# Attention score operands re-staged per head pair, with zero-padded full-depth stationary tiles and four slots

A Trainium2 kernel in raw Bass, reviewed for correctness before it was run.

## The reference

~~~python
import numpy as np
import jax
import jax.numpy as jnp
def _softmax(x, axis=-1):
    return jax.nn.softmax(x, axis=axis)
def _gelu(x):
    return jax.nn.gelu(x, approximate=True)
def _silu(x):
    return jax.nn.silu(x)
def _sigmoid(x):
    return jax.nn.sigmoid(x)
def _layernorm(x, axis=-1, eps=1e-05):
    m = jnp.mean(x, axis=axis, keepdims=True)
    v = jnp.var(x, axis=axis, keepdims=True)
    return (x - m) / jnp.sqrt(v + eps)
def _scatter_add(tgt, idx, src, axis=0):
    return tgt.at[idx].add(src)
def _segment_sum(src, seg, n):
    return jax.ops.segment_sum(src, seg, n)
kernel_name = 'mk_seq_postln_d1_jaxref_r4_720aa2'
def setup_inputs(seed: int=0):
    np.random.seed(seed)
    _w = jnp.asarray
    def _L0_attn_setup():
        import math
        import jax, jax.numpy as jnp
        import numpy as np
        def _expmap0(u):
            u0 = u[..., :1]
            us = u[..., 1:]
            mink = -u0 * u0 + jnp.sum(us * us, axis=-1, keepdims=True)
            nomin = jnp.sqrt(jnp.maximum(mink, 1e-08))
            r = jnp.sinh(nomin) * u / nomin
            space = r[..., 1:]
            time = jnp.sqrt(1.0 + jnp.sum(space * space, axis=-1, keepdims=True))
            return jnp.concatenate([time, space], axis=-1)
        key = jax.random.key(seed)
        B, T, E, H = (2, 256, 256, 16)
        ks = jax.random.split(key, 8)
        s = 0.02
        return {'x': jax.random.normal(ks[0], (B, T, E), jnp.float32), 'Wqkv': jax.random.normal(ks[1], (3 * E, E), jnp.float32) * s, 'bqkv': jnp.zeros((3 * E,), jnp.float32), 'Wout': jax.random.normal(ks[2], (E, E), jnp.float32) * s, 'bout': jnp.zeros((E,), jnp.float32), 'Wimp': jax.random.normal(ks[3], (1, E), jnp.float32) * s, 'bimp': jnp.zeros((1,), jnp.float32), 'Walpha': jax.random.normal(ks[4], (H, E), jnp.float32) * s, 'balpha': jnp.zeros((H,), jnp.float32), 'spike_threshold': jnp.asarray(0.5, jnp.float32), 'log_k': jnp.full((H,), 0.54, jnp.float32), 'qk_scale': jnp.asarray(0.1, jnp.float32)}
    _L0_attn_in = _L0_attn_setup()
    def _L0_ffn_setup():
        import jax, jax.numpy as jnp
        import numpy as np
        B, S, D, H, E, F, K = (2, 256, 256, 16, 8, 1024, 2)
        EPS = 1e-05
        def _layernorm(x, g, b):
            mu = jnp.mean(x, axis=-1, keepdims=True)
            var = jnp.mean(jnp.square(x - mu), axis=-1, keepdims=True)
            return (x - mu) * jax.lax.rsqrt(var + EPS) * g + b
        key = jax.random.key(seed)
        ks = jax.random.split(key, 12)
        w = lambda k, shape: jax.random.normal(k, shape, dtype=jnp.float32) * 0.02
        return {'x': jax.random.normal(ks[0], (B, S, D), dtype=jnp.float32), 'ln1_g': jnp.ones((D,), jnp.float32), 'ln1_b': jnp.zeros((D,), jnp.float32), 'ln2_g': jnp.ones((D,), jnp.float32), 'ln2_b': jnp.zeros((D,), jnp.float32), 'Wq': w(ks[1], (D, D)), 'Wk': w(ks[2], (D, D)), 'Wv': w(ks[3], (D, D)), 'Wo': w(ks[4], (D, D)), 'Wg': w(ks[5], (D, E)), 'W1': w(ks[6], (E, D, F)), 'b1': jnp.zeros((E, F), jnp.float32), 'W2': w(ks[7], (E, F, D)), 'b2': jnp.zeros((E, D), jnp.float32)}
    _L0_ffn_in = _L0_ffn_setup()
    _d = {'L0_attn_x': _L0_attn_in['x'], 'L0_attn_Wqkv': _L0_attn_in['Wqkv'], 'L0_attn_bqkv': _L0_attn_in['bqkv'], 'L0_attn_Wout': _L0_attn_in['Wout'], 'L0_attn_bout': _L0_attn_in['bout'], 'L0_attn_Wimp': _L0_attn_in['Wimp'], 'L0_attn_bimp': _L0_attn_in['bimp'], 'L0_attn_Walpha': _L0_attn_in['Walpha'], 'L0_attn_balpha': _L0_attn_in['balpha'], 'L0_attn_spike_threshold': _L0_attn_in['spike_threshold'], 'L0_attn_log_k': _L0_attn_in['log_k'], 'L0_attn_qk_scale': _L0_attn_in['qk_scale'], 'L0_ffn_ln1_g': _L0_ffn_in['ln1_g'], 'L0_ffn_ln1_b': _L0_ffn_in['ln1_b'], 'L0_ffn_ln2_g': _L0_ffn_in['ln2_g'], 'L0_ffn_ln2_b': _L0_ffn_in['ln2_b'], 'L0_ffn_Wq': _L0_ffn_in['Wq'], 'L0_ffn_Wk': _L0_ffn_in['Wk'], 'L0_ffn_Wv': _L0_ffn_in['Wv'], 'L0_ffn_Wo': _L0_ffn_in['Wo'], 'L0_ffn_Wg': _L0_ffn_in['Wg'], 'L0_ffn_W1': _L0_ffn_in['W1'], 'L0_ffn_b1': _L0_ffn_in['b1'], 'L0_ffn_W2': _L0_ffn_in['W2'], 'L0_ffn_b2': _L0_ffn_in['b2']}
    _x0 = _d['L0_attn_x']
    _d['L0_attn_x'] = jax.random.normal(jax.random.fold_in(jax.random.key(seed), 1), (8, 512, 256), dtype=_x0.dtype)
    del _x0
    return _d
def reference(L0_attn_x, L0_attn_Wqkv, L0_attn_bqkv, L0_attn_Wout, L0_attn_bout, L0_attn_Wimp, L0_attn_bimp, L0_attn_Walpha, L0_attn_balpha, L0_attn_spike_threshold, L0_attn_log_k, L0_attn_qk_scale, L0_ffn_ln1_g, L0_ffn_ln1_b, L0_ffn_ln2_g, L0_ffn_ln2_b, L0_ffn_Wq, L0_ffn_Wk, L0_ffn_Wv, L0_ffn_Wo, L0_ffn_Wg, L0_ffn_W1, L0_ffn_b1, L0_ffn_W2, L0_ffn_b2):
    def _L0_attn_ref(x, Wqkv, bqkv, Wout, bout, Wimp, bimp, Walpha, balpha, spike_threshold, log_k, qk_scale):
        import math
        import jax, jax.numpy as jnp
        import numpy as np
        def _expmap0(u):
            u0 = u[..., :1]
            us = u[..., 1:]
            mink = -u0 * u0 + jnp.sum(us * us, axis=-1, keepdims=True)
            nomin = jnp.sqrt(jnp.maximum(mink, 1e-08))
            r = jnp.sinh(nomin) * u / nomin
            space = r[..., 1:]
            time = jnp.sqrt(1.0 + jnp.sum(space * space, axis=-1, keepdims=True))
            return jnp.concatenate([time, space], axis=-1)
        B, T, C = x.shape
        H = log_k.shape[0]
        D = C // H
        importance = jax.nn.sigmoid(x @ Wimp.T + bimp)
        spikes = (importance > spike_threshold).astype(x.dtype)
        spike_mask = spikes.reshape(B, 1, T, 1)
        alpha = jax.nn.sigmoid(x @ Walpha.T + balpha)
        alpha = jnp.transpose(alpha, (0, 2, 1))[..., None]
        qkv = (x @ Wqkv.T + bqkv).reshape(B, T, 3, H, D)
        q = jnp.transpose(qkv[:, :, 0], (0, 2, 1, 3))
        k = jnp.transpose(qkv[:, :, 1], (0, 2, 1, 3))
        v = jnp.transpose(qkv[:, :, 2], (0, 2, 1, 3))
        scores_euclid = jnp.einsum('bhtd,bhsd->bhts', q, k) / math.sqrt(D)
        safe_scale = jax.nn.sigmoid(qk_scale) * 1.5
        qn = q / jnp.maximum(jnp.linalg.norm(q, axis=-1, keepdims=True), 1e-12) * safe_scale
        kn = k / jnp.maximum(jnp.linalg.norm(k, axis=-1, keepdims=True), 1e-12) * safe_scale
        q_hyp = _expmap0(qn)
        k_hyp = _expmap0(kn)
        inner = -jnp.einsum('bhti,bhsi->bhts', q_hyp[..., :1], k_hyp[..., :1]) + jnp.einsum('bhtd,bhsd->bhts', q_hyp[..., 1:], k_hyp[..., 1:])
        curv_k = (jax.nn.softplus(log_k) + 1e-06).reshape(1, H, 1, 1)
        mdot = jnp.maximum(-inner, 1.0 + 1e-06)
        dist = jnp.arccosh(mdot)
        scores_hyper = -(dist * dist) / curv_k
        scores = (1.0 - alpha) * scores_euclid + alpha * scores_hyper
        causal = jnp.tril(jnp.ones((T, T), bool))
        scores = jnp.where(causal[None, None], scores, -jnp.inf)
        attn = jax.nn.softmax(scores, axis=-1) * spike_mask
        y = jnp.einsum('bhts,bhsd->bhtd', attn, v)
        y = jnp.transpose(y, (0, 2, 1, 3)).reshape(B, T, C)
        return y @ Wout.T + bout
    def _L0_ffn_ref(x, ln1_g, ln1_b, ln2_g, ln2_b, Wq, Wk, Wv, Wo, Wg, W1, b1, W2, b2):
        import jax, jax.numpy as jnp
        import numpy as np
        B, S, D, H, E, F, K = (2, 256, 256, 16, 8, 1024, 2)
        EPS = 1e-05
        def _layernorm(x, g, b):
            mu = jnp.mean(x, axis=-1, keepdims=True)
            var = jnp.mean(jnp.square(x - mu), axis=-1, keepdims=True)
            return (x - mu) * jax.lax.rsqrt(var + EPS) * g + b
        Bb, Ss, Dd = x.shape
        Dh = Dd // H
        h = _layernorm(x, ln1_g, ln1_b)
        q = (h @ Wq).reshape(Bb, Ss, H, Dh)
        k = (h @ Wk).reshape(Bb, Ss, H, Dh)
        v = (h @ Wv).reshape(Bb, Ss, H, Dh)
        scores = jnp.einsum('bqhd,bkhd->bhqk', q, k) / jnp.sqrt(jnp.float32(Dh))
        attn = jax.nn.softmax(scores, axis=-1)
        ctx = jnp.einsum('bhqk,bkhd->bqhd', attn, v).reshape(Bb, Ss, Dd)
        x = x + ctx @ Wo
        m = _layernorm(x, ln2_g, ln2_b)
        xt = m.reshape(-1, Dd)
        T = xt.shape[0]
        probs = jax.nn.softmax(xt @ Wg, axis=-1)
        wts, idx = jax.lax.top_k(probs, K)
        wts = wts / jnp.sum(wts, axis=-1, keepdims=True)
        h1 = jax.nn.gelu(jnp.einsum('td,edf->etf', xt, W1) + b1[:, None, :])
        ye = jnp.einsum('etf,efd->etd', h1, W2) + b2[:, None, :]
        sel = ye[idx, jnp.arange(T)[:, None], :]
        moe_out = jnp.sum(wts[..., None] * sel, axis=1).reshape(Bb, Ss, Dd)
        return x + moe_out
    x = L0_attn_x
    x = _layernorm(x + _L0_attn_ref(x, L0_attn_Wqkv, L0_attn_bqkv, L0_attn_Wout, L0_attn_bout, L0_attn_Wimp, L0_attn_bimp, L0_attn_Walpha, L0_attn_balpha, L0_attn_spike_threshold, L0_attn_log_k, L0_attn_qk_scale), axis=-1)
    x = _layernorm(x + _L0_ffn_ref(x, L0_ffn_ln1_g, L0_ffn_ln1_b, L0_ffn_ln2_g, L0_ffn_ln2_b, L0_ffn_Wq, L0_ffn_Wk, L0_ffn_Wv, L0_ffn_Wo, L0_ffn_Wg, L0_ffn_W1, L0_ffn_b1, L0_ffn_W2, L0_ffn_b2), axis=-1)
    return x
_drawn_inputs = setup_inputs
def setup_inputs(seed=0):
    import zlib
    import numpy as np
    out = dict(_drawn_inputs(seed))
    spreads = {'L0_attn_bqkv': (0.0, 0.336),
     'L0_attn_bout': (0.0, 0.1),
     'L0_attn_balpha': (0.0, 0.8),
     'L0_attn_log_k': (0.5400000214576721, 0.6),
     'L0_ffn_ln1_g': (1.0, 0.6),
     'L0_ffn_ln1_b': (0.0, 0.8),
     'L0_ffn_ln2_g': (1.0, 0.6),
     'L0_ffn_ln2_b': (0.0, 1.568),
     'L0_ffn_b1': (0.0, 0.621),
     'L0_ffn_b2': (0.0, 0.62)}
    factors = {'L0_attn_Wqkv': 6.058,
     'L0_attn_Wimp': 3.079,
     'L0_attn_Walpha': 8.0,
     'L0_ffn_Wq': 8.0,
     'L0_ffn_Wk': 8.0,
     'L0_ffn_Wv': 5.623,
     'L0_ffn_Wo': 5.742}
    for name, (base, spread) in spreads.items():
        noise = np.random.default_rng([zlib.crc32(name.encode()), seed]).standard_normal(out[name].shape)
        drawn = base * np.exp(spread * noise) if base else spread * noise
        out[name] = jnp.asarray(drawn.astype(out[name].dtype))
    for name, factor in factors.items():
        out[name] = (out[name] * factor).astype(out[name].dtype)
    return out
~~~

## The kernel before

This version passed the check below.

Parts that the change does not touch are left out, as marked.

~~~python
from contextlib import ExitStack
from math import factorial, log
import concourse.bass as bass
from concourse import mybir
ALU = mybir.AluOpType
ACT = mybir.ActivationFunctionType
AX = mybir.AxisListType
F32 = mybir.dt.float32
F16 = mybir.dt.float16
BF16 = mybir.dt.bfloat16
P = 128
EPS = 1e-5
MASKED = 1e30
LOG_OFFSET = 0.92431640625
LOG_GAIN = 0.0015895932404133247
CUBIC_LIN = -410.5611091772769
CUBIC_GAIN = -0.0022214880475452344
CUBIC_BASE = 7.643709854001822
LOG_FLOOR = log(LOG_GAIN * (1.0 + 1e-6 + LOG_OFFSET))
SINH = [1.0 / factorial(2 * k + 1) for k in range(8)]
def build(nc, a, out):
    x_d = a["L0_attn_x"]
    B, T, C = x_d.shape
    H = a["L0_attn_log_k"].shape[0]
    D = C // H
    E, _, F = a["L0_ffn_W1"].shape
    NT = T // P
    N = B * NT
    CH = C // P
    FC = F // P
    HPC = H // CH
    G = 4
    NG = H // G
    R3 = 3 * D
    QKW = 2 * C
    VAI = C + H + 1
    WCOL = QKW + VAI
    W = [P * (i + 1) for i in range(NT)]
    OFF = {3: 0, 2: 512, 0: 896, 1: 1024}
    SW = sum(W)
    REGIONS = [[3], [2, 0], [1]]
# ... lines 42 to 44 left out
    ROWS = 2 * P
    SLOTS = N + E - 1
    x2_d = nc.dram_tensor("x2_scratch", [B, P, NT, C], F32, kind="Internal").ap()
    BLOCKS = 2 * SLOTS
    SCALE = 128.0
    PER_E = CH * F
    PIECE = F
    WPIECES = 2 * E * PER_E // PIECE
    wp_d = nc.dram_tensor("weight_planes", [4, P, E * PER_E], F16, kind="Internal").ap()
    xm_d = nc.dram_tensor("rows_scratch", [N, P, C], F32, kind="Internal").ap()
    yr_d = nc.dram_tensor("results_scratch", [2 * N + BLOCKS, P, C], F32, kind="Internal").ap()
    with ExitStack() as top:
        def sem(name):
            return top.enter_context(nc.semaphore(name))
        def sb(ctx, name, shape, dt=F32):
            return ctx.enter_context(nc.sbuf_tensor(name, shape, dt))
        X = sb(top, "X", [P, N, C])
        ident = sb(top, "ident", [P, P])
        identb = sb(top, "identb", [P, P], BF16)
        epsc = sb(top, "epsc", [P, 1])
        mis = top.enter_context(nc.psum_tensor("misc", [P, 512], F32))
        setup_pool = sem("setup_pool")
        passed = sem("passed")
        with ExitStack() as ctx:
            SUB = 4
            GROUPS = B * NG
            HEADS = B * H
            PERIOD = SUB * H
            STGS = 3
            NPT = 5
            NXL = 3
            NYZ = 5
            SHIFT = 64.0
            KEEP = 1700
            POS = {0: (0, 0), 1: (512, 0), 3: (896, 384), 2: (1024, 0)}
            WT = sb(ctx, "WT", [P, CH, WCOL])
            WOT = sb(ctx, "WOT", [P, CH, C])
            mask = sb(ctx, "mask", [P, P], BF16)
            identh = sb(ctx, "identh", [P, P], F16)
            shiftc = sb(ctx, "shiftc", [P, P], F16)
            bias = sb(ctx, "bias", [P, WCOL])
            bout = sb(ctx, "bout", [P, C])
# ... lines 87 to 89 left out
            XI = sb(ctx, "XI", [P, NT, C])
            XR = sb(ctx, "XRa", [P, NT, C])
            xT = sb(ctx, "xT", [P, CH, T])
            QK = sb(ctx, "QK", [P, NT, QKW])
            SQ = sb(ctx, "SQ", [P, NT, 2 * H, D])
            HY = SQ
            QE = XI
            AI = sb(ctx, "AI", [P, 2, NT, H + 1])
            st = sb(ctx, "st", [P, 10, NT * 2 * H])
            stat = sb(ctx, "stat", [P, NT, 5 * H])
            root = stat
            gsc = sb(ctx, "gsc", [P, 2, 2, NT, H])
            spk = sb(ctx, "spk", [P, 3, NT])
            QF = sb(ctx, "QFa", [P, 2, T])
            HI = sb(ctx, "HI", [P, 2, T], F16)
            LO = sb(ctx, "LO", [P, 2, T], F16)
            STG = sb(ctx, "STG", [P, STGS, 4, 2, T], F16)
            VS = sb(ctx, "VSa", [P, 2, NT, H, 32])
            XL = sb(ctx, "XL", [P, NXL, SW])
            YZ = sb(ctx, "YZ", [P, NYZ, SW])
            PT = sb(ctx, "PTa", [P, NPT, SW])
            DG = sb(ctx, "DG", [P, 2, NT, P], F16)
            mn = sb(ctx, "mn", [P, 2, NT])
            yT = sb(ctx, "yTa", [P, T])
            Y = sb(ctx, "Y", [P, 2, NT, C])
            YT = xT
# ... lines 116 to 120 left out
            mP = [ctx.enter_context(nc.psum_tensor(f"mP{i}", [P, 512], F32)) for i in range(2)]
            SeP = [ctx.enter_context(nc.psum_tensor(f"SeP{i}", [P, 512], F32)) for i in range(2)]
            tP = [ctx.enter_context(nc.psum_tensor(f"tPa{i}", [P, 512], F32)) for i in range(2)]
            avP = ctx.enter_context(nc.psum_tensor("avP", [P, 512], F32))
            planes_d = nc.dram_tensor("planes_a_scratch", [2, 2, 4 * CH, P, T], F16, kind="Internal").ap()
            WL = PT[:, :, :].rearrange("p g w -> p (g w)")
            WQR = WL[:, 0:6 * C].rearrange("p (r c) -> p r c", r=6)
            WOR = WL[:, 6 * C:8 * C].rearrange("p (r c) -> p r c", r=2)
            WAR = WL[:, 8 * C:9 * C]
# ... lines 130 to 138 left out
            with nc.Block() as block:
# ... lines 140 to 157 left out
                    act.wait_ge(sc_one, 2)
                    act.activation(st[:, 4, 0:H], st[:, 3, 0:H], ACT.Ln).then_inc(sc_ln, 1)
                @block.gpsimd
                def _(pool):
                    pool.memset(ident[:, :], 0.0).then_inc(setup_pool, 1)
                    pool.memset(mask[:, :], 0.0).then_inc(setup_pool, 1)
                    pool.memset(epsc[:, :], EPS).then_inc(setup_pool, 1)
                    pool.memset(shiftc[:, :], -SHIFT).then_inc(setup_pool, 1)
                    pool.memset(VS[:, :, :, :, :].rearrange("p s i h d -> p (s i h d)"), 0.0).then_inc(setup_pool, 1)
                    pool.wait_ge(setup_pool, 5)
                    for par in range(2):
                        pool.memset(STG[64 * par + 32:64 * par + 64, :, 2, :, :], 1.0).then_inc(setup_pool, 1)
                        pool.wait_ge(setup_pool, 6 + 2 * par)
                        pool.memset(STG[64 * par + 32:64 * par + 64, :, 3, :, :], -LOG_OFFSET).then_inc(setup_pool, 1)
                        pool.wait_ge(setup_pool, 7 + 2 * par)
                    pool.memset(VS[:, :, :, :, :].rearrange("p s i h d -> p (s i h) d")[:, :, D:D + 1], 1.0).then_inc(setup_pool, 1)
                    pool.affine_select(out=ident[:, :], in_=ident[:, :], compare_op=ALU.not_equal, fill=1.0,
                                       base=0, pattern=[[-1, P]], channel_multiplier=1).then_inc(setup_pool, 1)
                    pool.affine_select(out=mask[:, :], in_=mask[:, :], compare_op=ALU.is_ge, fill=MASKED,
                                       base=0, pattern=[[-1, P]], channel_multiplier=1).then_inc(setup_pool, 1)
                    pool.wait_ge(setup_pool, 12)
                    pool.tensor_copy(identb[:, :], ident[:, :]).then_inc(setup_pool, 1)
                    pool.tensor_scalar(identh[:, :], ident[:, :], 1.0 / SHIFT, 0.0, ALU.mult, ALU.add).then_inc(setup_pool, 1)
                @block.tensor
                def _(pe):
                    pe.wait_ge(setup_pool, 14)
                    pe.wait_ge(a_w_loaded, 64)
                    n = 0
                    for r in range(8):
                        src = WQR[:, r, :] if r < 6 else WOR[:, r - 6, :]
                        if n >= 1:
                            pe.wait_ge(wt_free, n)
                        for k in range(CH):
                            mm = pe.transpose(mis[:, k * P:(k + 1) * P], src[:, k * P:(k + 1) * P], ident[:, :])
                        mm.then_inc(wt_full, 1)
# ... lines 193 to 199 left out
                def _(dve):
# ... lines 201 to 220 left out
                    for r in range(8):
                        dve.wait_ge(wt_full, r + 1)
                        dst = WT[:, :, r * P:(r + 1) * P] if r < 6 else WOT[:, :, (r - 6) * P:(r - 5) * P]
                        dve.tensor_copy(dst, mis[:, 0:C].rearrange("p (k c) -> p k c", k=CH)).then_inc(wt_free, 1)
                    dve.wait_ge(wt_full, 9)
                    dve.tensor_copy(WT[:, :, 3 * C:WCOL],
# ... lines 227 to 243 left out
            pl_stored = [sem(f"pl_stored_a{i}") for i in range(2)]
            staged = [sem(f"stage_full{i}") for i in range(STGS)]
            m_full = sem("m_full")
            ln_ready = sem("ln_ready")
# ... lines 248 to 250 left out
            hyp_ready = sem("hyp_ready")
            se_full = sem("se_full")
            comb_ready = sem("comb_ready")
            dg_ready = sem("dg_ready")
# ... lines 255 to 265 left out
            PIECES = [("x", 0, -72), ("x", 1, -69), ("q", 0, -66), ("q", 1, -63), ("q", 2, -60), ("q", 3, -57), ("a", 0, -54),
# ... lines 267 to 269 left out
            UNIT = {"e": 0, "k": CH, "h": 2 * CH}
            BEGIN = -84
            END = PERIOD * (B - 1) + 160
            def at_batch(n, offset):
                d = n - offset
                return d // PERIOD if d % PERIOD == 0 and 0 <= d // PERIOD < B else None
            def at_group(n, offset):
                d = n - offset
                return d // (SUB * G) if d % (SUB * G) == 0 and 0 <= d // (SUB * G) < GROUPS else None
            def at_norm(n, early, late):
                b = at_batch(n, late)
                if b is not None and b + 3 < B:
                    return b
                b = at_batch(n, early)
                return b if b is not None and b + 3 >= B else None
            nth = {}
            units = {}
            for n in range(BEGIN, END):
                for kind, i, offset in PIECES:
                    b = at_batch(n, offset)
                    if b is not None:
                        nth[kind, i, b] = len(nth)
# ... lines 292 to 294 left out
            def pieces(n, delay, kinds):
                return [(kind, i, at_batch(n - delay, offset)) for kind, i, offset in PIECES
                        if kind in kinds and at_batch(n - delay, offset) is not None]
            with nc.Block() as block:
                @block.sync
                def _(sp):
                    for n in range(BEGIN, END):
# ... lines 302 to 305 left out
                            sp.dma_start(XI[:, :, :], x_t[b]).then_inc(x_loaded, 16)
                        b = at_batch(n, 90)
                        if b is not None:
                            if b >= 1:
                                sp.wait_ge(pb_out, nth["w", 1, b - 1] + 1)
                            sp.dma_start(XR[:, :, :], x_t[b]).then_inc(xr_loaded, 16)
                        for kind, i, b in pieces(n, 3, "keh"):
                            u = units[kind, i, b]
                            if kind == "k" and i == 0 and b >= 2:
                                for g in range(NG * (b - 2), NG * (b - 1)):
                                    sp.wait_ge(staged[g % STGS], 320 * (g // STGS + 1))
                            sp.wait_ge(lo_ready, u + 1)
                            row = UNIT[kind] + i
                            sp.dma_start(planes_d[b % 2, 0, row], HI[:, u % 2, :]).then_inc(pl_stored[u % 2], 16)
                            sp.dma_start(planes_d[b % 2, 1, row], LO[:, u % 2, :]).then_inc(pl_stored[u % 2], 16)
                        g = at_group(n, -16)
                        if g is not None:
                            b, gg = g // NG, g % NG
                            if gg == 0:
                                for i in range(2):
                                    sp.wait_ge(pl_stored[i], 32 * 2 * CH * (b + 1))
                            if g >= STGS:
                                sp.wait_ge(se_full, G * NT * (g - STGS + 1))
                            rows = planes_d[b % 2].rearrange("l (o c) (q s r d) t -> l c q s r d o t", c=CH, q=2, s=2, r=2)
                            for s in range(2):
                                for par in range(2):
                                    dst = 64 * par
                                    hi, lo = rows[0, gg // 2, gg % 2, s, par], rows[1, gg // 2, gg % 2, s, par]
                                    sp.dma_start(STG[dst:dst + D, g % STGS, :, s, :], hi).then_inc(staged[g % STGS], 16)
                                    for qk in range(2):
                                        first, second = (hi, lo) if qk == 0 else (lo, hi)
                                        sp.dma_start(STG[dst + D:dst + 2 * D, g % STGS, qk:4:2, s, :],
                                                     first[:, qk:4:2]).then_inc(staged[g % STGS], 16)
                                        sp.dma_start(STG[dst + 2 * D:dst + 3 * D, g % STGS, qk:4:2, s, :],
                                                     second[:, qk:4:2]).then_inc(staged[g % STGS], 16)
                @block.gpsimd
                def _(pool):
                    for n in range(BEGIN, END):
                        s, t = n // SUB, n % SUB
                        for kind, i, b in pieces(n, 2, "q"):
                            if i == 0 and b >= 1:
                                pool.wait_ge(pb_full, nth["h", 3, b - 1] + 1)
                            pool.wait_ge(pb_out, nth["q", i, b] + 1)
                            pool.tensor_tensor(SQ[:, i, :, :].rearrange("p h d -> p (h d)"), QK[:, i, :], QK[:, i, :],
# ... lines 350 to 389 left out
                def _(act):
                    act.preload_act_table_set("natural_log_exp_and_others")
                    for n in range(BEGIN, END):
# ... lines 393 to 417 left out
                        if 0 <= h < HEADS:
# ... lines 419 to 423 left out
                            act.activation(w, w, ACT.Square, bias=gsc[:, b % 2, 1, i, hh:hh + 1],
                                           scale=gsc[:, b % 2, 0, i, hh:hh + 1]).then_inc(hyp_ready, 1)
                        g = at_group(n, SUB * 10)
                        if g is not None:
                            act.wait_ge(av_full, g + 1)
# ... lines 429 to 431 left out
                        for kind, i, b in pieces(n, 1, "xkehy"):
# ... lines 433 to 436 left out
                            elif kind == "y":
                                act.activation(YT[:, i, :], mis[:, :], ACT.Copy).then_inc(pb_out, 1)
                            else:
                                u = units[kind, i, b]
                                if u >= 2:
# ... lines 442 to 453 left out
                        if b is not None:
                            act.wait_ge(var_ready, b + 1)
                            act.activation(sd[:, 0, :], mv[:, :, 1], ACT.Sqrt, bias=epsc[:, :]).then_inc(sd_ready, 1)
                            rooted = True
                        if rooted:
                            act.preload_act_table_set("natural_log_exp_and_others")
                @block.tensor
                def _(pe):
                    def op(h, o, lo, hi):
                        j = h % G
                        depth = R3 + 1 if o >= 2 else R3
                        return STG[64 * (j % 2):64 * (j % 2) + depth, (h // G) % STGS, o, j // 2, lo:hi]
                    def value_rows(i, b, r):
                        for k in range(CH):
                            mm = pe.matmul(mis[:, r * C:(r + 1) * C], xT[:, k, (2 * i + r) * P:(2 * i + r + 1) * P],
                                           WT[:, k, QKW:QKW + C], start=(k == 0), stop=(k == CH - 1))
                        return mm
                    def output_rows(i, b, r):
                        for k in range(CH):
                            mm = pe.matmul(mis[:, r * C:(r + 1) * C], YT[:, k, (2 * i + r) * P:(2 * i + r + 1) * P],
                                           WOT[:, k, :], start=(k == 0), stop=(k == CH - 1))
                        return mm
                    def columns(n):
                        s, t = n // SUB, n % SUB
                        total = 0
                        if 0 <= s - 3 < HEADS:
                            total += W[NT - 1 - t] + P
                        if t < 3 and 0 <= s < HEADS:
                            total += sum(W[i] for i in REGIONS[t])
                        if t < 3 and 0 <= s - 5 < HEADS:
                            total += (T + 4 * 2 * P, T + 4 * 2 * P, 2 * P + 2 * 2 * P)[t]
                        for k in range(NT):
                            if at_group(n, SUB * 9 + k) is not None:
                                total += 4 * (T - k * P)
                        if at_group(n, SUB * 10 + 2) is not None:
                            total += NT * 2 * P
                        for kind, i, b in pieces(n, 0, "xqakevhyw"):
                            total += {"q": 4 * CH * T, "v": 4 * CH * C, "w": 4 * CH * C, "a": 8 * P}.get(kind, NT * 2 * P)
                        for kind, i, b in pieces(n, 1, "vw"):
                            total += 4 * CH * C
                        return total
                    for n in range(BEGIN, END):
                        s, t = n // SUB, n % SUB
                        h = s - 3
                        if 0 <= h < HEADS:
                            i = NT - 1 - t
                            tc = NT * h + t
                            if tc >= 2:
                                pe.wait_ge(comb_ready, tc - 1)
                            pe.matmul(SeP[tc % 2][:, 0:W[i]], op(h, 0, i * P, (i + 1) * P), op(h, 1, 0, W[i]), start=True, stop=False)
                            mm = pe.matmul(SeP[tc % 2][:, i * P:W[i]], identb[:, :], mask[:, :], start=False, stop=True)
                            mm.then_inc(se_full, 1)
                        if t < 3 and 0 <= s < HEADS:
                            rc = 3 * s + t
                            if t == 0 and s % G == 0:
                                pe.wait_ge(staged[(s // G) % STGS], 320 * (s // G // STGS + 1))
                            if rc >= 2:
                                pe.wait_ge(ln_ready, rc - 1)
                            at = 0
                            for i in REGIONS[t]:
                                mm = pe.matmul(mP[rc % 2][:, at:at + W[i]], op(s, 2, i * P, (i + 1) * P), op(s, 3, 0, W[i]),
                                               start=True, stop=True)
                                at += W[i]
                            mm.then_inc(m_full, 1)
                        h = s - 5
                        if t < 3 and 0 <= h < HEADS:
                            xc = 3 * h + t
                            if t == 0:
                                pe.wait_ge(dg_ready, h + 1)
                            if xc >= 2:
                                pe.wait_ge(p_ready, xc - 1)
                            first = True
                            for k in ([0], [1, 3], [2])[t]:
                                at = POS[k][1]
                                for i in range(k, NT):
                                    pe.matmul(tP[xc % 2][:, at + (i - k) * P:at + (i - k + 1) * P],
                                              YZ[:, h % NYZ, OFF[i] + k * P:OFF[i] + (k + 1) * P], ident[:, :],
                                              is_transpose=True, start=first, stop=False)
                                    first = False
                            for k in ([0], [1, 3], [2])[t]:
                                at = POS[k][1]
# ... lines 535 to 538 left out
                        for k in range(NT):
                            g = at_group(n, SUB * 9 + k)
                            if g is None:
                                continue
                            b = g // NG
                            if k == 0:
                                if g >= 1:
                                    pe.wait_ge(yb_ready, g)
                                if g % NG == 0:
                                    pe.wait_ge(pb_out, nth["v", 1, b] + 1)
                                pe.wait_ge(p_ready, 3 * G * (g + 1))
                            for j in range(G):
                                at = POS[k][0]
                                mm = pe.matmul(avP[32 * j:32 * (j + 1), k * P:T], VS[:, b % 2, k, G * (g % NG) + j, :],
                                               PT[:, (G * g + j) % NPT, at:at + T - k * P], start=(k == 0), stop=(k == NT - 1))
                            if k == NT - 1:
# ... lines 555 to 561 left out
                        for kind, i, b in pieces(n, 0, "xqakevhyw"):
# ... lines 563 to 593 left out
                            elif kind == "y":
                                pe.wait_ge(yb_ready, NG * (b + 1))
                                for r in range(NT):
                                    mm = pe.transpose(mis[:, r * P:(r + 1) * P], Y[:, b % 2, r, i * P:(i + 1) * P], ident[:, :])
# ... lines 598 to 612 left out
                def _(dve):
# ... lines 614 to 622 left out
                    for n in range(BEGIN, END):
# ... lines 624 to 630 left out
                        if 0 <= h < HEADS:
# ... lines 632 to 635 left out
                            dve.wait_ge(hyp_ready, tc + 1)
                            dve.wait_ge(se_full, tc + 1)
                            w = YZ[:, h % NYZ, OFF[i]:OFF[i] + W[i]]
                            dve.tensor_tensor_reduce(out=w, in0=SeP[tc % 2][:, 0:W[i]], in1=w, scale=1.0, scalar=3e38,
# ... lines 640 to 665 left out
                        for kind, i, b in pieces(n, 1, "qa") + pieces(n, 2, "vw"):
# ... lines 667 to 675 left out
                            elif kind == "v":
                                if i == 0 and b >= 2:
                                    dve.wait_ge(av_full, NG * (b - 1))
                                for r in range(2):
                                    ins = dve.tensor_tensor(VS[:, b % 2, 2 * i + r, :, 0:D],
# ... lines 681 to 755 left out
        LG = sb(top, "LG", [P, N, E])
        gcol = sb(top, "gcol", [P, 4, CH])
        with ExitStack() as ctx:
            NP = H // 2
            TP = 2 * NT
            PAIRS = B * NP
            GROUPS = B * NG
            TILES = PAIRS * TP
            LAG = 5 * TP
            AUG = R3 + 2
            SHIFT = 256.0
            RT = NT // 2
            WQ = sb(ctx, "WQ", [P, CH, 3 * C])
            WO = sb(ctx, "WO", [P, CH, C])
            WG = sb(ctx, "WG", [P, CH, E])
            XN = sb(ctx, "XN", [P, NT, C])
            hT = sb(ctx, "hT", [P, 2, CH, T])
            QF = sb(ctx, "QF", [P, 2 * CH, T])
            HI = sb(ctx, "HIb", [P, 2 * CH, T], F16)
            LO = sb(ctx, "LOb", [P, 2 * CH, T], F16)
            STG = sb(ctx, "STGb", [P, 2, 2, NP, T], F16)
            VS = sb(ctx, "VS", [P, 2, NT, H, 32])
            PT = sb(ctx, "PT", [P, 4, 2, NT, T])
            NM = sb(ctx, "NM", [P, 2, 2 * TP])
            NMR = sb(ctx, "NMR", [2 * TP, 2, 2, P], F16)
            nmf = sb(ctx, "nmf", [2 * TP, P])
            yT = sb(ctx, "yT", [P, T])
            Y = sb(ctx, "Yb", [P, 2, NT, C])
            rin = sb(ctx, "rinb", [P, NT, G])
            YT = sb(ctx, "YTb", [P, CH, T])
            X2 = sb(ctx, "X2", [P, NT, C])
            RS = sb(ctx, "RS", [P, NT, C])
            WST = X[:, 0:4, :].rearrange("p n c -> p (n c)")
            WHI = X[:, 4:6, :].rearrange("p n c -> p (n c)").bitcast(F16)
            WLO = X[:, 6:8, :].rearrange("p n c -> p (n c)").bitcast(F16)
# ... lines 791 to 794 left out
            shift_d = nc.dram_tensor("shift_scratch", [2, 2, 2 * TP, P], F16, kind="Internal").ap()
            planes_d = nc.dram_tensor("planes_scratch", [2, 2, 2 * CH, P, T], F16, kind="Internal").ap()
            sP = [ctx.enter_context(nc.psum_tensor(f"sP{i}", [P, 512], F32)) for i in range(2)]
            tP = [ctx.enter_context(nc.psum_tensor(f"tP{i}", [P, 512], F32)) for i in range(3)]
            avP = ctx.enter_context(nc.psum_tensor("avPb", [P, 512], F32))
            bank = [mis, ctx.enter_context(nc.psum_tensor("bankb", [P, 512], F32))]
# ... lines 801 to 841 left out
            BEGIN = slot(-15, 0)
            END = slot(NP * (B - 1) + 26, 0)
            def at_batch(n, step, t):
                d = n - slot(step, t)
                b = d // (NP * TP)
                return b if d % (NP * TP) == 0 and 0 <= b < B else None
            def at_group(n, step, t):
                d = n - slot(step, t)
                g = d // (2 * TP)
# ... lines 851 to 861 left out
            USES = [("h", 0, -11, 0), ("h", 1, -11, 4), ("q", 0, -8, 1), ("q", 1, -8, 5), ("q", 2, -7, 1), ("q", 3, -7, 5),
# ... lines 863 to 871 left out
            with nc.Block() as block:
                @block.sync
                def _(sp):
# ... lines 875 to 882 left out
                    for n in range(BEGIN, END):
# ... lines 884 to 899 left out
                        if g is not None:
# ... lines 901 to 906 left out
                            for par in range(2):
                                row = 64 * par + R3
                                sp.dma_start(STG[row:row + 2, b % 2, 0, p0:p0 + 2, :],
                                             shift_d[g % 2, :, TP * par:TP * par + TP, :].rearrange("r (q i) t -> r q (i t)", q=2)).then_inc(shifted[g % 2], 16)
                        b = at_batch(n, -6, 0)
                        if b is not None:
                            if b >= 2:
                                sp.wait_ge(staged[b % 2], 192 * (b // 2))
                            sp.wait_ge(blo, 4 * b + 4)
                            sp.dma_start(planes_d[b % 2, 0].rearrange("u p t -> p u t"), HI[:, :, :]).then_inc(pl_stored, 16)
                            sp.dma_start(planes_d[b % 2, 1].rearrange("u p t -> p u t"), LO[:, :, :]).then_inc(pl_stored, 16)
                        for half in range(2):
                            b = at_batch(n, -5, 2 + 8 * half)
# ... lines 920 to 922 left out
                            if b is not None:
# ... lines 924 to 930 left out
                                for jj, planes in [(0, (0, 0)), (1, (0, 1)), (2, (1, 0))]:
                                    for qk in range(2):
                                        src = planes_d[b % 2, planes[qk], 2 * qk:2 * qk + 2].rearrange("c (hh r d) t -> r d (c hh) t", r=2, d=D)
                                        dst = 64 * par + D * jj
                                        sp.dma_start(STG[dst:dst + D, b % 2, qk, :, :], src[par]).then_inc(staged[b % 2], 16)
                        b = at_batch(n, 21, 6)
                        if b is not None:
# ... lines 938 to 945 left out
                def _(pool):
# ... lines 947 to 949 left out
                    for n in range(BEGIN, END):
# ... lines 951 to 967 left out
                        for half in range(2):
                            b = at_batch(n, 20, 4 * half)
                            if b is not None:
                                rows = slice(RT * half, RT * (half + 1))
                                xr = X[:, NT * b + RT * half:NT * b + RT * (half + 1), :]
                                pool.wait_ge(bank_out, nth["w", half, b] + 1)
                                pool.tensor_tensor(X2[:, rows, :], X2[:, rows, :], xr, ALU.add).then_inc(x2_ready, 1)
                                pool.wait_ge(x2_ready, 2 * b + half + 1)
                                if half == 0 and b >= 1:
                                    pool.wait_ge(stored_x, 16 * b)
                                pool.tensor_tensor(RS[:, rows, :], X2[:, rows, :], xr, ALU.add).then_inc(rs_ready, 1)
                        b = at_batch(n, 22, 3)
                        if b is not None:
# ... lines 981 to 986 left out
                def _(act):
                    for n in range(BEGIN, END):
# ... lines 989 to 995 left out
                        if 0 <= x < TILES:
# ... lines 997 to 999 left out
                            act.wait_ge(t_full, x + 1)
                            act.activation(PT[:, p % 4, par, kt, :], tP[x % 3][:, :], ACT.Exp).then_inc(exp_done, 1)
                        g = at_group(n, 8, 0)
                        if g is not None:
# ... lines 1004 to 1015 left out
                        for kind, i, step, t in USES:
# ... lines 1017 to 1027 left out
                            elif kind == "q":
                                if b >= 1:
                                    act.wait_ge(blo, 4 * (b - 1) + i + 1)
                                act.activation(QF[:, i, :], src[:, :], ACT.Copy,
                                               scale=float(D) ** -0.5 if i < CH else 1.0).then_inc(bank_out, 1)
                            elif kind == "v":
                                if b >= 2:
                                    act.wait_ge(av_full, NG * (b - 1))
                                act.activation(VS[:, b % 2, RT * i:RT * (i + 1), :, 0:D].rearrange("p i h d -> p (i h) d"),
                                               src[:, :].rearrange("p (r d) -> p r d", d=D), ACT.Copy).then_inc(bank_out, 1)
# ... lines 1038 to 1051 left out
                def _(pe):
                    pe.wait_ge(b_set, 2)
                    def turned(dst, rows, k):
                        for i in range(NT):
                            mm = pe.transpose(dst[:, i * P:(i + 1) * P], rows(i)[:, k * P:(k + 1) * P], ident[:, :])
                        return mm
                    for n in range(BEGIN, END):
                        if 0 <= n < TILES:
                            p, i, par = n // TP, n % TP // 2, n % 2
                            b, q = p // NP, p % NP
                            if n % (NP * TP) == 0:
                                pe.wait_ge(staged[b % 2], 192 * (b // 2 + 1))
                            if n >= 2:
                                pe.wait_ge(max_done, n - 1)
                            base = 64 * par
                            pe.matmul(sP[n % 2][:, :], STG[base:base + R3, b % 2, 0, q, i * P:(i + 1) * P],
                                      STG[base:base + R3, b % 2, 1, q, :], start=True, stop=True).then_inc(s_full, 1)
                        x = n - LAG
                        if 0 <= x < TILES:
# ... lines 1071 to 1078 left out
                            pe.matmul(tP[x % 3][:, :], STG[base:base + AUG, b % 2, 1, q, kt * P:(kt + 1) * P],
                                      STG[base:base + AUG, b % 2, 0, q, :], start=True, stop=True).then_inc(t_full, 1)
                        g = at_group(n, 2, 6)
                        if g is not None:
# ... lines 1083 to 1111 left out
                        for kind, i, step, t in USES:
# ... lines 1113 to 1134 left out
                            elif kind == "y":
                                pe.wait_ge(by_ready, NG * (b + 1))
                                mm = turned(dst, lambda r: Y[:, b % 2, r, :], i)
                            elif kind == "w":
# ... lines 1139 to 1154 left out
                def _(dve):
# ... lines 1156 to 1167 left out
                    for n in range(BEGIN, END):
                        if n == slot(-14, 4):
                            for par in range(2):
                                dve.memset(STG[64 * par + 32:64 * par + 64, :, 1, :, :], SHIFT).then_inc(stg_set, 1)
                        k = at_piece(n, 5)
                        if k is not None:
# ... lines 1174 to 1227 left out
        with ExitStack() as ctx:
            WHOLE = 12582912.0
            COLS = 2 * N
            KEYS = N // 2
            counts = [KEYS, SLOTS, P, BLOCKS, 1, COLS, BLOCKS, E]
            NUMS = sum(counts)
# ... lines 1234 to 1240 left out
            with ExitStack() as early:
                HS = sb(early, "HS", [P, 2, F])
                HT = sb(early, "HT", [P, 2, F])
                rowhot = sb(early, "rowhot", [P, COLS, P], BF16)
            H32 = sb(ctx, "H32", [P, 4, 2, ROWS])
            HH = sb(ctx, "HH", [P, 2, FC, ROWS], F16)
            HL = sb(ctx, "HL", [P, 2, FC, ROWS], F16)
            XS = sb(ctx, "XS", [P, 2, 2, C])
            YS = sb(ctx, "YS", [P, 2, 2, C])
            XT = sb(ctx, "XT", [P, CH, ROWS])
# ... lines 1251 to 1264 left out
            XH = sb(ctx, "XH", [P, 2, CH, ROWS], F16)
            XLO = sb(ctx, "XLO", [P, 2, CH, ROWS], F16)
# ... lines 1267 to 1274 left out
            hP = [ctx.enter_context(nc.psum_tensor(f"hP{i}", [P, 512], F32)) for i in range(4)]
            yP = [ctx.enter_context(nc.psum_tensor(f"yP{i}", [P, 512], F32)) for i in range(2)]
# ... lines 1277 to 1326 left out
            LOOPS = (SLOTS - 3) // 2
            assert SLOTS == 2 * LOOPS + 3
            with nc.Block() as block:
# ... lines 1330 to 1518 left out
                def _(dve):
# ... lines 1520 to 1647 left out
                    split_h(0, 1, 1, 4)
                    def pair(q, first):
                        for s in range(2):
                            split_h(1 - s, 8 * q + (4 * s + 5), 2 * q + (s + 2), 10 * q + (5 * s + 8))
# ... lines 1652 to 1663 left out
                    def invert(b):
                        dve.wait_ge(sd3, b + 1)
                        dve.reciprocal(sd[:, b % 2, 1, :], sd[:, b % 2, 0, :]).then_inc(inv_done, 1)
                    def offset(b):
                        dve.wait_ge(inv_done, b + 1)
                        dve.scalar_tensor_tensor(sd[:, b % 2, 2, :], mv[:, b % 2, :, 0], -1.0, sd[:, b % 2, 1, :],
# ... lines 1670 to 1693 left out
def kernel(**inputs):
# ... lines 1695 to 1699 left out
    for name, value in inputs.items():
# ... lines 1701 to 1704 left out
        args[name] = nc.dram_tensor(f"in_{name}", v.shape, mybir.dt.from_np(v.dtype), kind="ExternalInput").ap()
    shape = inputs["L0_attn_x"].shape
    out = nc.dram_tensor("out_x", shape, F32, kind="ExternalOutput").ap()
# ... lines 1708 to 1710 left out
~~~

## The change

The score matmuls of the first attention phase are changed from 48- or 49-row contractions to full 128-row ones. Two heads share one moving tile `SMV`, and each head has a stationary tile in `SST` whose other half is zero, so the neighbour's rows contribute nothing. The log offset moves from one row of ones to sixteen rows of 1/16. Staging now runs per pair of heads through four slots, which keeps the same SBUF footprint with a finer prefetch.

~~~diff
--- before.py
+++ after.py
@@ -69,9 +69,10 @@
             SUB = 4
             GROUPS = B * NG
             HEADS = B * H
             PERIOD = SUB * H
-            STGS = 3
+            STGS = 4
+            LOADS = 16 * 2 * 6
             NPT = 5
             NXL = 3
             NYZ = 5
             SHIFT = 64.0
@@ -102,9 +103,10 @@
             spk = sb(ctx, "spk", [P, 3, NT])
             QF = sb(ctx, "QFa", [P, 2, T])
             HI = sb(ctx, "HI", [P, 2, T], F16)
             LO = sb(ctx, "LO", [P, 2, T], F16)
-            STG = sb(ctx, "STG", [P, STGS, 4, 2, T], F16)
+            SST = sb(ctx, "SST", [P, STGS, 2, 2, T], F16)
+            SMV = sb(ctx, "SMV", [P, STGS, 2, T], F16)
             VS = sb(ctx, "VSa", [P, 2, NT, H, 32])
             XL = sb(ctx, "XL", [P, NXL, SW])
             YZ = sb(ctx, "YZ", [P, NYZ, SW])
             PT = sb(ctx, "PTa", [P, NPT, SW])
@@ -163,25 +165,26 @@
                     pool.memset(mask[:, :], 0.0).then_inc(setup_pool, 1)
                     pool.memset(epsc[:, :], EPS).then_inc(setup_pool, 1)
                     pool.memset(shiftc[:, :], -SHIFT).then_inc(setup_pool, 1)
                     pool.memset(VS[:, :, :, :, :].rearrange("p s i h d -> p (s i h d)"), 0.0).then_inc(setup_pool, 1)
-                    pool.wait_ge(setup_pool, 5)
+                    pool.memset(SST[:, :, :, :, :].rearrange("p g o r t -> p (g o r t)").bitcast(F32), 0.0).then_inc(setup_pool, 1)
+                    pool.memset(SMV[:, :, 0, :], 0.0).then_inc(setup_pool, 1)
+                    pool.memset(SMV[:, :, 1, :], -LOG_OFFSET).then_inc(setup_pool, 1)
+                    pool.wait_ge(setup_pool, 8)
                     for par in range(2):
-                        pool.memset(STG[64 * par + 32:64 * par + 64, :, 2, :, :], 1.0).then_inc(setup_pool, 1)
-                        pool.wait_ge(setup_pool, 6 + 2 * par)
-                        pool.memset(STG[64 * par + 32:64 * par + 64, :, 3, :, :], -LOG_OFFSET).then_inc(setup_pool, 1)
-                        pool.wait_ge(setup_pool, 7 + 2 * par)
+                        pool.memset(SST[64 * par + 32:64 * par + 64, :, 1, par, :], 1.0 / 16).then_inc(setup_pool, 1)
+                        pool.wait_ge(setup_pool, 9 + par)
                     pool.memset(VS[:, :, :, :, :].rearrange("p s i h d -> p (s i h) d")[:, :, D:D + 1], 1.0).then_inc(setup_pool, 1)
                     pool.affine_select(out=ident[:, :], in_=ident[:, :], compare_op=ALU.not_equal, fill=1.0,
                                        base=0, pattern=[[-1, P]], channel_multiplier=1).then_inc(setup_pool, 1)
                     pool.affine_select(out=mask[:, :], in_=mask[:, :], compare_op=ALU.is_ge, fill=MASKED,
                                        base=0, pattern=[[-1, P]], channel_multiplier=1).then_inc(setup_pool, 1)
-                    pool.wait_ge(setup_pool, 12)
+                    pool.wait_ge(setup_pool, 13)
                     pool.tensor_copy(identb[:, :], ident[:, :]).then_inc(setup_pool, 1)
                     pool.tensor_scalar(identh[:, :], ident[:, :], 1.0 / SHIFT, 0.0, ALU.mult, ALU.add).then_inc(setup_pool, 1)
                 @block.tensor
                 def _(pe):
-                    pe.wait_ge(setup_pool, 14)
+                    pe.wait_ge(setup_pool, 15)
                     pe.wait_ge(a_w_loaded, 64)
                     n = 0
                     for r in range(8):
                         src = WQR[:, r, :] if r < 6 else WOR[:, r - 6, :]
@@ -275,8 +278,11 @@
                 return d // PERIOD if d % PERIOD == 0 and 0 <= d // PERIOD < B else None
             def at_group(n, offset):
                 d = n - offset
                 return d // (SUB * G) if d % (SUB * G) == 0 and 0 <= d // (SUB * G) < GROUPS else None
+            def at_pair(n, offset):
+                d = n - offset
+                return d // (2 * SUB) if d % (2 * SUB) == 0 and 0 <= d // (2 * SUB) < HEADS // 2 else None
             def at_norm(n, early, late):
                 b = at_batch(n, late)
                 if b is not None and b + 3 < B:
                     return b
@@ -311,34 +317,29 @@
                             sp.dma_start(XR[:, :, :], x_t[b]).then_inc(xr_loaded, 16)
                         for kind, i, b in pieces(n, 3, "keh"):
                             u = units[kind, i, b]
                             if kind == "k" and i == 0 and b >= 2:
-                                for g in range(NG * (b - 2), NG * (b - 1)):
-                                    sp.wait_ge(staged[g % STGS], 320 * (g // STGS + 1))
+                                for pr in range(H // 2 * (b - 1) - STGS, H // 2 * (b - 1)):
+                                    sp.wait_ge(staged[pr % STGS], LOADS * (pr // STGS + 1))
                             sp.wait_ge(lo_ready, u + 1)
                             row = UNIT[kind] + i
                             sp.dma_start(planes_d[b % 2, 0, row], HI[:, u % 2, :]).then_inc(pl_stored[u % 2], 16)
                             sp.dma_start(planes_d[b % 2, 1, row], LO[:, u % 2, :]).then_inc(pl_stored[u % 2], 16)
-                        g = at_group(n, -16)
-                        if g is not None:
-                            b, gg = g // NG, g % NG
-                            if gg == 0:
+                        pr = at_pair(n, -12)
+                        if pr is not None:
+                            b, pp = pr // (H // 2), pr % (H // 2)
+                            if pp == 0:
                                 for i in range(2):
                                     sp.wait_ge(pl_stored[i], 32 * 2 * CH * (b + 1))
-                            if g >= STGS:
-                                sp.wait_ge(se_full, G * NT * (g - STGS + 1))
-                            rows = planes_d[b % 2].rearrange("l (o c) (q s r d) t -> l c q s r d o t", c=CH, q=2, s=2, r=2)
-                            for s in range(2):
-                                for par in range(2):
-                                    dst = 64 * par
-                                    hi, lo = rows[0, gg // 2, gg % 2, s, par], rows[1, gg // 2, gg % 2, s, par]
-                                    sp.dma_start(STG[dst:dst + D, g % STGS, :, s, :], hi).then_inc(staged[g % STGS], 16)
-                                    for qk in range(2):
-                                        first, second = (hi, lo) if qk == 0 else (lo, hi)
-                                        sp.dma_start(STG[dst + D:dst + 2 * D, g % STGS, qk:4:2, s, :],
-                                                     first[:, qk:4:2]).then_inc(staged[g % STGS], 16)
-                                        sp.dma_start(STG[dst + 2 * D:dst + 3 * D, g % STGS, qk:4:2, s, :],
-                                                     second[:, qk:4:2]).then_inc(staged[g % STGS], 16)
+                            if pr >= STGS:
+                                sp.wait_ge(se_full, 2 * NT * (pr - STGS + 1))
+                            rows = planes_d[b % 2].rearrange("l (o c) (s r d) t -> l c s r d o t", c=CH, s=NG, r=2)
+                            for par in range(2):
+                                hi, lo = rows[0, pp // NG, pp % NG, par], rows[1, pp // NG, pp % NG, par]
+                                for jj, (still, moving) in enumerate([(hi, hi), (hi, lo), (lo, hi)]):
+                                    dst = 64 * par + D * jj
+                                    sp.dma_start(SST[dst:dst + D, pr % STGS, :, par, :], still[:, 0:4:2]).then_inc(staged[pr % STGS], 16)
+                                    sp.dma_start(SMV[dst:dst + D, pr % STGS, :, :], moving[:, 1:4:2]).then_inc(staged[pr % STGS], 16)
                 @block.gpsimd
                 def _(pool):
                     for n in range(BEGIN, END):
                         s, t = n // SUB, n % SUB
@@ -459,11 +460,11 @@
                             act.preload_act_table_set("natural_log_exp_and_others")
                 @block.tensor
                 def _(pe):
                     def op(h, o, lo, hi):
-                        j = h % G
-                        depth = R3 + 1 if o >= 2 else R3
-                        return STG[64 * (j % 2):64 * (j % 2) + depth, (h // G) % STGS, o, j // 2, lo:hi]
+                        if o % 2 == 0:
+                            return SST[:, (h // 2) % STGS, o // 2, h % 2, lo:hi]
+                        return SMV[:, (h // 2) % STGS, o // 2, lo:hi]
                     def value_rows(i, b, r):
                         for k in range(CH):
                             mm = pe.matmul(mis[:, r * C:(r + 1) * C], xT[:, k, (2 * i + r) * P:(2 * i + r + 1) * P],
                                            WT[:, k, QKW:QKW + C], start=(k == 0), stop=(k == CH - 1))
@@ -504,10 +505,10 @@
                             mm = pe.matmul(SeP[tc % 2][:, i * P:W[i]], identb[:, :], mask[:, :], start=False, stop=True)
                             mm.then_inc(se_full, 1)
                         if t < 3 and 0 <= s < HEADS:
                             rc = 3 * s + t
-                            if t == 0 and s % G == 0:
-                                pe.wait_ge(staged[(s // G) % STGS], 320 * (s // G // STGS + 1))
+                            if t == 0 and s % 2 == 0:
+                                pe.wait_ge(staged[(s // 2) % STGS], LOADS * (s // 2 // STGS + 1))
                             if rc >= 2:
                                 pe.wait_ge(ln_ready, rc - 1)
                             at = 0
                             for i in REGIONS[t]:
~~~

## The check

The check is the build for the chip, then a run in the instruction-level simulator with its race detector on. The run must end, and the outputs must be finite and agree with the reference within bounds. The ways it can end:

A. it passes
B. a data race: two accesses to the same memory (SBUF, PSUM or DRAM) that nothing orders, a PSUM bank conflict among them
C. a semaphore race: a wait that different increments can meet, or an increment or clear that is not ordered with a wait and can change what the wait sees
D. deadlock or hang: instructions wait on each other for ever, whether the build finds the cycle, the simulator stops, or the run times out
E. NaN or inf turns up in an output or on the way
F. wrong values: finite, but they differ from the reference by more than the check allows
G. a read of memory that was never written or still holds another tile's data, or an access out of bounds
H. the build refuses the kernel: no space, an operand or instruction that the hardware rules do not allow, or a check of the builder such as low-precision accumulation
I. the chip stops the program with an error

## The review, before the run

Sizes used: B=8, H=16, D=16, NT=4, CH=2, NG=4, T=512, SUB=4, PERIOD=64, HEADS=128. That gives 64 pairs.

**Slot reuse of SST and SMV (SP writes, PE reads).** Pair pr is issued at n = 8pr-12 after `sp.wait_ge(se_full, 2 * NT * (pr - STGS + 1))`, which is 8(pr-3). `se_full` rises four times per head, so this value means every head through 2pr-7 is done, the last of pair pr-4. The hyperbolic matmul reads a head at step s and the Euclidean one reads it at s+3. The increment sits on the later mask matmul, so both reads precede it in PE order. The count is exact.

**Staged counts.** Each pair issues 2 halves × 3 planes × 2 tensors = 12 DMAs, or 192 increments, equal to `LOADS = 16 * 2 * 6`. PE waits for `LOADS * (s // 2 // STGS + 1)` at every even head, before its first read. The DMA page of the Trainium skill says only the full count proves that the data landed. Pair pr+4 shares the semaphore but is issued only after PE consumed pair pr, so its increments cannot meet the earlier wait.

**planes_d reuse.** Batch b overwrites the parity of batch b-2. SP now waits for the last four pairs of b-2, 8(b-1)-4 to 8(b-1)-1, one per semaphore. Each cumulative value also covers the first four pairs of that batch. The last of these pairs is issued at n = 64b-84. The `k` piece comes after the `a` piece at 64b-54, so SP never waits for a DMA it has not issued.

**Deadlock.** This is the tightest spot. SP at n = 8pr-12 waits for PE at n = 8pr-13; the old margin was five steps. PE up to that point needs only loads that SP issued earlier. Pair pr itself is first needed at n = 8pr. Plane stores for a batch were issued before the old point 64b-16, so waiting for `pl_stored` at 64b-12 is later still and safe. No cycle appears in the visible code.

**Indices.** `(s r d)` with s=4, r=2 maps head = 8c+2s+r, and pp = 4c+s, matching `pp // NG, pp % NG`. Rows o=0,2 go to SST and o=1,3 to SMV, matching `o // 2` in `op`. The plane pairs (hi,hi), (hi,lo), (lo,hi) are those of the old loop. Both sides of each DMA are [16, 2, 512].

**Uninitialised data and NaN.** All of SST is zeroed and both halves of SMV are filled. DMAs overwrite rows 0–47 of each 64-row half. Rows 48–63 keep 1/16 against -LOG_OFFSET for the hyperbolic operands and 0 against 0 for the Euclidean ones. The other head's SMV rows are covered by the same 192-count wait, so the zero stationary rows multiply data already loaded.

**Numerics.** LOG_OFFSET is 1893/2048, exact in fp16, and 1/16 is exact. Sixteen such products sum to -LOG_OFFSET up to fp32 rounding near 1e-7. Only accumulation order changes, so an expert flip would need a near tie.

**Setup semaphore.** Eight memsets precede `wait_ge(setup_pool, 8)`. The two 1/16 memsets reach 9 and 10, and VS and the two selects reach 13. The copies reach 14 and 15, and PE waits for 15. The 1/16 memsets overlap the zero fill only after the wait. The two SMV memsets touch disjoint columns.

**Space and operands.** STG took 3·4·2·512·2 = 24,576 bytes per partition. SST takes 16,384 and SMV 8,192, the same total. The zero fill through `.bitcast(F32)` covers 8,192 halves as 4,096 words from an aligned start. Depth 128 is a legal contraction. One more semaphore is used.

**Least trust.** `setup_pool` belongs to the outer scope, and an omitted line could hold an absolute wait against the old total of 14. The widening bitcast and the one-step SP margin come next. Nothing shown contradicts any of them.

Chances: A 89%, B 2%, C 1%, D 2%, E 1%, F 2%, G 1%, H 2%, I 0%.

Forecast: A

## The result

The version passed the check. It also gave the right result on a Trainium2 chip.

## An earlier try

An earlier version of this change failed with a data race:

~~~text
RaceCondition: Serialization hazard (Pool instruction with Q7 core 0 writing SBUF partitions 32-47 then Pool instruction with Q7 core 2 writing SBUF partitions 32-47): the earlier instruction is Pool instruction #13 and engine Pool is only synchronized with Pool instructions through #12 when the current instruction issues; two Q7 cores both reading, or both writing, the same 16 SBUF partitions at the same time can corrupt data and hang the Pool engine (seen on trn2 hardware). Make the Pool engine wait for the earlier instruction's completion before it issues the current one.
Earlier instruction:
I-81 :  PL Memset wait:S[setup_pool]>=8 out=[dt.float16@SST_set+263168:[[8192, 32], [2048, 4], [1, 512]]] mode=Const constant=11264  update:S[setup_pool]++1
Current instruction:
I-83 :  PL Memset out=[dt.float32@VSa_set+16:[[4096, 128], [32, 128]]] mode=Const constant=1065353216  update:S[setup_pool]++1
~~~

From that version to this one:

~~~diff
--- before.py
+++ after.py
@@ -166,18 +166,19 @@
                     pool.memset(epsc[:, :], EPS).then_inc(setup_pool, 1)
                     pool.memset(shiftc[:, :], -SHIFT).then_inc(setup_pool, 1)
                     pool.memset(VS[:, :, :, :, :].rearrange("p s i h d -> p (s i h d)"), 0.0).then_inc(setup_pool, 1)
                     pool.memset(SST[:, :, :, :, :].rearrange("p g o r t -> p (g o r t)").bitcast(F32), 0.0).then_inc(setup_pool, 1)
                     pool.memset(SMV[:, :, 0, :], 0.0).then_inc(setup_pool, 1)
                     pool.memset(SMV[:, :, 1, :], -LOG_OFFSET).then_inc(setup_pool, 1)
                     pool.wait_ge(setup_pool, 8)
                     for par in range(2):
                         pool.memset(SST[64 * par + 32:64 * par + 64, :, 1, par, :], 1.0 / 16).then_inc(setup_pool, 1)
+                        pool.wait_ge(setup_pool, 9 + par)
                     pool.memset(VS[:, :, :, :, :].rearrange("p s i h d -> p (s i h) d")[:, :, D:D + 1], 1.0).then_inc(setup_pool, 1)
                     pool.affine_select(out=ident[:, :], in_=ident[:, :], compare_op=ALU.not_equal, fill=1.0,
                                        base=0, pattern=[[-1, P]], channel_multiplier=1).then_inc(setup_pool, 1)
                     pool.affine_select(out=mask[:, :], in_=mask[:, :], compare_op=ALU.is_ge, fill=MASKED,
                                        base=0, pattern=[[-1, P]], channel_multiplier=1).then_inc(setup_pool, 1)
                     pool.wait_ge(setup_pool, 13)
                     pool.tensor_copy(identb[:, :], ident[:, :]).then_inc(setup_pool, 1)
                     pool.tensor_scalar(identh[:, :], ident[:, :], 1.0 / SHIFT, 0.0, ALU.mult, ALU.add).then_inc(setup_pool, 1)
                 @block.tensor
~~~

## Which parts matter

Each of these was run through the same check:

- the change without its part at lines 178 to 183 (from `pool.wait_ge(setup_pool, 12)`) of the kernel before: passed the check

## Why

**Pool setup, decided by the earlier try.** After the wait for 8, two memsets write 1/16 into `SST[64 * par + 32:64 * par + 64, :, 1, par, :]`. Each covers 32 partitions. The next instruction, the memset of ones into `VS`, covers all 128.

Without `pool.wait_ge(setup_pool, 9 + par)` the check stopped with a race. The memset starting at partition 32, which is the `par = 0` trip, and the `VS` memset reach partitions 32-47 through different Q7 cores. The tensors are disjoint; the clash is over partitions, not bytes. The trip `par = 1` waits for 10, which covers both memsets before `VS` starts. Whether the wait for 9 alone is needed was not run. The 128-partition instructions that follow one another unwaited, `VS` and the two selects, passed.

**Setup totals.** With the old values 12 and 14 put back, the check still passed. The new order has `VS` as increment 11, the `ident` select 12, the `mask` select 13 and the `identb` copy 14. So 12 still covers the select that writes `ident`, which both copies read, and of what Pool writes the setup transposes shown read only `ident`. Raising the waits to 13 and 15 keeps the old coverage, but this check does not need it.

**Slots.** SP loads pair `pr` after `sp.wait_ge(se_full, 2 * NT * (pr - STGS + 1))`, which is 8(pr-3). Each head adds four increments, so heads up to 2pr-7 have finished, the last of pair pr-4. Their hyperbolic operands, `op(s, 2, ...)` and `op(s, 3, ...)`, were read earlier on PE. A bound one head lower would let a load overwrite operands still to be read (not run).

**Loads.** Twelve DMAs per pair give 192, equal to `LOADS = 16 * 2 * 6`. The wait covers both heads. That matters because each full-depth matmul also reads the neighbour's `SMV` rows, even though zeros multiply them. A wait for only one half would leave that read unordered (not run).

**Planes.** Before batch b overwrites `planes_d[b % 2]`, SP waits on the last four pairs of batch b-2, one on each of the four semaphores. The counts are cumulative, so the batch's first four pairs are covered too. Waiting on the last pair alone would leave three semaphores unchecked (not run).

**Zero halves.** The loads write `SST[dst:dst + D, pr % STGS, :, par, :]` with `dst = 64 * par + D * jj`, so a head's stationary tile receives data only in its own half. The other half keeps the setup zeros for the whole phase. Rows 48–63 of the head's own half of the hyperbolic tile keep 1/16 against `-LOG_OFFSET`. Sixteen products give the offset that one row of ones gave before. A 1/16 fill into both halves would have doubled it and mixed in the neighbour's rows 32–47 (not run).

**Not settled.** Only the Pool wait and the two totals were varied. The other orderings rest on the code, on a clean pass with the race detector on, and on a right result on the chip.

## On a chip

This version also gave the right result on a Trainium2 chip, so for the run made there the question is closed. In general one right run on a chip leaves open how the Q7 cores interleave: the skill's GPSIMD page says consecutive Pool instructions are no barrier between cores, and the earlier try's message says two cores writing the same 16 partitions at the same time can corrupt data and hang the engine.

## The review in hindsight

The forecast was right. The count of `se_full` against pairs, the 192 per pair, and the check that both halves of `SMV` are loaded before the zero rows multiply them decided it. The doubt about an omitted absolute wait on `setup_pool` is answered by the pass; the run with 12 and 14 kept shows the two visible totals could even have stayed as they were.

There is one omission. The setup paragraph says "The two 1/16 memsets reach 9 and 10, and VS and the two selects reach 13" and treats the waits as bookkeeping. It looked for overlapping bytes and found the zero fill ordered and the `SMV` columns disjoint. It did not ask what `pool.wait_ge(setup_pool, 9 + par)` orders, although `SST` and `VS` share no bytes. The partition range `64 * par + 32:64 * par + 64` next to a 128-partition memset was the sign to ask: neighbouring Pool instructions with different partition starts. That core 0 then writes partitions 32-47 is stated in the earlier try's message, which the review did not have. That wait was the line whose absence broke the earlier try, and the review did not name it.

## What to carry to other kernels

When Pool setup mixes writes on a partition sub-range with full-height ones and their partition starts differ, put a completion wait between them even if the tensors are disjoint: the earlier try failed on exactly that. A wait that seems to protect no shared bytes may be protecting shared partitions, so find what it orders before dropping it. When a setup sequence gains increments, recount what each absolute wait must cover; here the old totals still covered the data shown to be read, and the run with them passed.
